# A change to a kernel

A Trainium2 kernel in Tile for eight cores. Each change is traced through the code before it is run; then its result is given, and at the end why.

## The inputs

From the reference program:

~~~python
kernel_name = 'mk_perceiver_d1_seqx_r2_476550'
~~~

The reference program's inputs, by name, type and shape, before any split over the cores:

~~~text
x: bfloat16 [1, 512, 512]
ctx_1024: bfloat16 [1, 8192, 512]
L0_xattn_in_proj_weight: bfloat16 [1536, 512]
L0_xattn_in_proj_bias: bfloat16 [1536]
L0_xattn_out_proj_weight: bfloat16 [512, 512]
L0_xattn_out_proj_bias: bfloat16 [512]
L0_attn_in_proj_weight: bfloat16 [1536, 512]
L0_attn_in_proj_bias: bfloat16 [1536]
L0_attn_out_proj_weight: bfloat16 [512, 512]
L0_attn_out_proj_bias: bfloat16 [512]
L0_ffn_W_gate: bfloat16 [512, 8]
L0_ffn_W_in: bfloat16 [8, 512, 2048]
L0_ffn_b_in: bfloat16 [8, 2048]
L0_ffn_W_out: bfloat16 [8, 2048, 512]
L0_ffn_b_out: bfloat16 [8, 512]
~~~

## The kernel

This version passes the check below.

~~~python
from concourse import mybir
import concourse.bass as bass
F32 = mybir.dt.float32
BF = mybir.dt.bfloat16
I32 = mybir.dt.int32
U32 = mybir.dt.uint32
AF = mybir.ActivationFunctionType
OP = mybir.AluOpType
AX = mybir.AxisListType
PSUM = bass.MemoryType.PSUM
GROUPS = [list(range(8))]
SCALE = 1.0 / float(32.0 ** 0.5)
EPS = 1e-5
BIG = 4096.0
def input_shard_spec():
    return {}
def kernel(tc, ins, outs):
    nc = tc.nc
    V, A, G, T, S = nc.vector, nc.scalar, nc.gpsimd, nc.tensor, nc.sync
    xw = ins["L0_xattn_in_proj_weight"]
    xb = ins["L0_xattn_in_proj_bias"]
    ctx = ins["ctx_1024"][0]
    x_in = ins["x"][0]
    with (
        tc.tile_pool(name="cst", bufs=1) as cst,
        tc.tile_pool(name="wk", bufs=2) as wk,
        tc.tile_pool(name="ps", bufs=1, space=PSUM) as ps,
    ):
        def psS():
            return ps.tile([128, 3, 512], F32, tag="S", name="S", bufs=2)
        def psM():
            return ps.tile([128, 512], F32, tag="M", name="M", bufs=1)
        def psMb():
            return ps.tile([128, 8, 128], BF, tag="M", name="Mb", bufs=1)
        iotaJ = cst.tile([128, 128], F32, name="iotaJ")
        G.iota(iotaJ[:], [[1, 128]], base=0, channel_multiplier=0, allow_small_or_imprecise_dtypes=True)
        iotaP = cst.tile([128, 1], F32, name="iotaP")
        G.iota(iotaP[:], [[0, 1]], base=0, channel_multiplier=1, allow_small_or_imprecise_dtypes=True)
        mhalf = cst.tile([128, 1], F32, name="mhalf")
        G.memset(mhalf[:], -0.5)
        onesb = cst.tile([128, 128], BF, name="onesb")
        V.memset(onesb[:], 1.0)
        Vaug = cst.tile([128, 8, 16, 33], BF, name="Vaug")
        G.memset(Vaug[:, :, :, 32:33], 1.0)
        pay = [cst.tile([128, 532], BF, name=f"pay{q}") for q in range(4)]
        for q in range(4):
            G.memset(pay[q][:, 528:532], 0.0)
        xs = cst.tile([128, 4, 512], BF, name="xs")
        A.dma_start(out=xs[:, 0], in_=x_in[0:128, :])
        A.dma_start(out=xs[:, 1], in_=x_in[128:256, :])
        bqk = cst.tile([128, 2, 4], BF, name="bqk")
        A.dma_start(out=bqk[:], in_=xb[0:1024].rearrange("(s c p) -> p s c", p=128, s=2), allow_slow_non_contiguous=True)
        WkT = cst.tile([128, 4, 512], BF, name="WkT")
        WqT = cst.tile([128, 4, 512], BF, name="WqT")
        WvT = cst.tile([128, 4, 512], BF, name="WvT")
        cT = cst.tile([128, 4, 1024], BF, name="cT")
        S.dma_start_transpose(WkT[:, :, 0:128], xw[512:640, :])
        pid_s = S.partition_id()
        pid_v = V.partition_id()
        S.dma_start_transpose(cT[:, :, 0:512], ctx[bass.ds(pid_s * 1024, 512), :])
        S.dma_start_transpose(WqT[:, :, 0:128], xw[0:128, :])
        S.dma_start_transpose(cT[:, :, 512:1024], ctx[bass.ds(pid_s * 1024 + 512, 512), :])
        S.dma_start_transpose(WvT[:], xw[1024:1536, :])
        S.dma_start_transpose(WkT[:, :, 128:512], xw[640:1024, :])
        S.dma_start_transpose(WqT[:, :, 128:512], xw[128:512, :])
        bv_bc = cst.tile([128, 512], BF, name="bv_bc")
        A.dma_start(out=bv_bc[:], in_=xb[1024:1536].unsqueeze(0).to_broadcast([128, 512]))
        A.dma_start(out=xs[:, 2:4], in_=x_in[256:512, :].rearrange("(t p) e -> p t e", p=128))
        WoT = cst.tile([128, 4, 512], BF, name="WoT")
        S.dma_start_transpose(WoT[:], ins["L0_xattn_out_proj_weight"][:, :])
        Wo2T = cst.tile([128, 4, 512], BF, name="Wo2T")
        S.dma_start_transpose(Wo2T[:], ins["L0_attn_out_proj_weight"][:, :])
        Wv2 = cst.tile([128, 4, 512], BF, name="Wv2")
        aw = ins["L0_attn_in_proj_weight"].rearrange("(c j t d) e -> t j d c e", t=3, d=32, j=4)[2]
        ab = ins["L0_attn_in_proj_bias"].rearrange("(c j t d) -> t j d c", t=3, d=32, j=4)[2]
        bv2 = cst.tile([128, 4], BF, name="bv2")
        for j in range(4):
            A.dma_start(out=Wv2[32 * j:32 * j + 32, :], in_=aw[j])
            A.dma_start(out=bv2[32 * j:32 * j + 32, :], in_=ab[j], allow_slow_non_contiguous=True)
        rows = cst.tile([1, 3, 512], BF, name="rows")
        A.dma_start(out=rows[:, 0], in_=ins["L0_xattn_out_proj_bias"][:].unsqueeze(0))
        A.dma_start(out=rows[:, 1], in_=ins["L0_attn_out_proj_bias"][:].unsqueeze(0))
        Wg = cst.tile([128, 4, 8], BF, name="Wg")
        A.dma_start(out=Wg[:], in_=ins["L0_ffn_W_gate"].rearrange("(c p) e -> p c e", p=128))
        S.dma_start(out=rows[:, 2], in_=ins["L0_ffn_b_out"][bass.ds(pid_s, 1), :])
        b_in = cst.tile([128, 16], BF, name="b_in")
        S.dma_start(out=b_in[:], in_=ins["L0_ffn_b_in"][bass.ds(pid_s, 1), :].rearrange("o (m p) -> p (o m)", p=128), allow_slow_non_contiguous=True)
        Win = cst.tile([128, 4, 2048], BF, name="Win")
        S.dma_start(out=Win[:], in_=ins["L0_ffn_W_in"][bass.ds(pid_s, 1)].rearrange("o (c p) m -> p (o c) m", p=128))
        Wout = cst.tile([128, 16, 512], BF, name="Wout")
        S.dma_start(out=Wout[:], in_=ins["L0_ffn_W_out"][bass.ds(pid_s, 1)].rearrange("o (m p) d -> p (o m) d", p=128))
        ident = cst.tile([128, 128], BF, name="ident")
        V.tensor_scalar(ident[:], iotaJ[:], iotaP[:], None, OP.is_equal)
        tri = cst.tile([128, 128], BF, name="tri")
        V.tensor_scalar(tri[:], iotaJ[:], iotaP[:], None, OP.is_gt)
        def rsqrt(var, n):
            v = wk.tile([128, n], F32, name="rs_v", tag=f"rs_v{n}")
            V.tensor_scalar(v[:], var, EPS, None, OP.add)
            yi = wk.tile([128, n], I32, name="rs_i", tag=f"rs_i{n}")
            V.tensor_scalar(yi[:], v[:].bitcast(I32), -0.5, float(0x5F3759DF), OP.mult, OP.add)
            y = yi[:].bitcast(F32)
            for _ in range(2):
                t = wk.tile([128, n], F32, name="rs_t", tag=f"rs_t{n}")
                if n == 1:
                    V.scalar_tensor_tensor(t[:], y, v[:], y, OP.mult, OP.mult)
                else:
                    V.tensor_tensor(t[:], y, y, OP.mult)
                    V.tensor_tensor(t[:], t[:], v[:], OP.mult)
                V.tensor_scalar(t[:], t[:], -0.5, 1.5, OP.mult, OP.add)
                y2 = wk.tile([128, n], F32, name="rs_y", tag=f"rs_y{n}", bufs=3)
                V.tensor_tensor(y2[:], y, t[:], OP.mult)
                y = y2[:]
            return y
        def layernorm(dst, src, pool=False):
            st = wk.tile([128, 6], F32, name="bn_s", bufs=4)
            V.bn_stats(st[:], src)
            mv = wk.tile([128, 2], F32, name="bn_m", bufs=4)
            V.bn_aggr(mv[:], st[:])
            if pool:
                ve = wk.tile([128, 1], F32, name="bn_e", bufs=4)
                V.tensor_scalar(ve[:], mv[:, 1:2], EPS, None, OP.add)
                rt = wk.tile([128, 1], F32, name="bn_r", bufs=4)
                G.tensor_tensor(rt[:], ve[:], mhalf[:], OP.pow)
                r = rt[:]
            else:
                r = rsqrt(mv[:, 1:2], 1)
            V.tensor_scalar(dst, src, mv[:, 0:1], r, OP.subtract, OP.mult)
        def transpose4(src, name, eng=None):
            pt = psMb()
            for c in range(4):
                T.transpose(pt[:, c], src[:, c * 128:(c + 1) * 128], ident[:])
            dst = wk.tile([128, 4, 128], BF, name=name)
            V.tensor_copy(dst[:], pt[:, 0:4])
            return dst
        xnT = cst.tile([128, 4, 512], BF, name="xnT")
        KT = cst.tile([128, 4, 1024], BF, name="KT")
        QT = cst.tile([128, 4, 512], BF, name="QT")
        xn = {}
        def ln_x(t):
            xn[t] = wk.tile([128, 512], BF, name="xn", bufs=4)
            layernorm(xn[t][:], xs[:, t], pool=True)
        def tr_x(t):
            pt = psMb()
            for c in range(4):
                T.transpose(pt[:, c], xn[t][:, c * 128:(c + 1) * 128], ident[:])
            V.tensor_copy(xnT[:, :, t * 128:(t + 1) * 128], pt[:, 0:4])
        def k_proj(g, n):
            m = psM()
            for c in range(4):
                T.matmul(m[:], lhsT=WkT[:, c, g * 128:(g + 1) * 128], rhs=cT[:, c, n * 512:(n + 1) * 512], start=(c == 0), stop=(c == 3))
            V.tensor_scalar(KT[:, g, n * 512:(n + 1) * 512], m[:], bqk[:, 1, g:g + 1], None, OP.add)
        def q_proj(g, p):
            m = psM()
            for c in range(4):
                T.matmul(m[:, 0:256], lhsT=WqT[:, c, g * 128:(g + 1) * 128], rhs=xnT[:, c, p * 256:(p + 1) * 256], start=(c == 0), stop=(c == 3))
            V.tensor_scalar(QT[:, g, p * 256:(p + 1) * 256], m[:, 0:256], bqk[:, 0, g:g + 1], None, OP.add)
        def v_proj(g, n):
            m = psM()
            for k in range(4):
                kt = n * 4 + k
                for c in range(4):
                    T.matmul(m[:, k * 128:(k + 1) * 128], lhsT=cT[:, c, kt * 128:(kt + 1) * 128], rhs=WvT[:, c, g * 128:(g + 1) * 128], start=(c == 0), stop=(c == 3))
            V.tensor_tensor(Vaug[:, n * 4:n * 4 + 4, 4 * g:4 * g + 4, 0:32], m[:].rearrange("p (k h d) -> p k h d", d=32, h=4),
                            bv_bc[:, g * 128:(g + 1) * 128].rearrange("p (h d) -> p h d", d=32).unsqueeze(1).to_broadcast([128, 4, 4, 32]), OP.add)
        banks = [(qb, g, hf, j) for g in range(4) for qb in (0, 1) for hf in range(2) for j in range(4)]
        banks += [(qb, g, hf, j) for qb in (2, 3) for g in range(4) for hf in range(2) for j in range(4)]
        units = [banks[i:i + 3] for i in range(0, 128, 3)]
        accs = {}
        last_exp = [None]
        def emit_qk(u):
            s = psS()
            n = len(units[u])
            for kt in range(4):
                for b, (qb, g, hf, j) in enumerate(units[u]):
                    k0 = (hf * 4 + kt) * 128
                    T.matmul(s[:, b, kt * 128:(kt + 1) * 128], lhsT=KT[32 * j:32 * j + 32, g, k0:k0 + 128],
                             rhs=QT[32 * j:32 * j + 32, g, qb * 128:(qb + 1) * 128], start=True, stop=True)
            p = wk.tile([128, 3, 512], BF, name="P", bufs=4)
            last_exp[0] = A.activation(p[:, 0:n], s[:, 0:n], AF.Exp, scale=SCALE)
            return p
        def emit_av(p, b, bank):
            qb, g, hf, j = bank
            if hf == 0 and j == 0:
                accs[qb, g] = ps.tile([128, 132], F32, tag="acc", name="acc", bufs=1)
            ac = accs[qb, g]
            for kt in range(4):
                T.matmul(ac[:, j * 33:(j + 1) * 33], lhsT=p[:, b, kt * 128:(kt + 1) * 128], rhs=Vaug[:, hf * 4 + kt, 4 * g + j, :],
                         start=(hf == 0 and kt == 0), stop=(hf == 1 and kt == 3), skip_group_check=True)
            if hf == 1 and j == 3:
                V.tensor_copy(pay[qb][:, g * 132:(g + 1) * 132], ac[:])
                if g == 3:
                    gather_partials(qb)
                return True
            return False
        parts = {}
        def gather_partials(qb):
            every = wk.tile([128, 8, 532], BF, name="parts", tag="parts", bufs=3)
            with tc.collective(replica_groups=GROUPS, shared_outs=[every[:]], sems=1) as cc:
                (r,) = cc.sems
                n = cc.remote_dma_broadcast_einops(every[:], pay[qb][:], remote_sem=r, repeat="R p f -> S p R f")
                cc.wait_inc(r, n, acquire=[every[:]])
            parts[qb] = every
        WcT = cst.tile([128, 4, 512], BF, name="WcT")
        bc = cst.tile([1, 512], BF, name="bc")
        def w_comb(ec):
            m = psM()
            for c in range(4):
                T.matmul(m[:], lhsT=Wv2[:, c, ec * 128:(ec + 1) * 128], rhs=Wo2T[:, c, :], start=(c == 0), stop=(c == 3))
            V.tensor_copy(WcT[:, ec, :], m[:])
        def b_comb():
            m = psM()
            for c in range(4):
                T.matmul(m[0:1, :], lhsT=bv2[:, c:c + 1], rhs=Wo2T[:, c, :], start=(c == 0), stop=(c == 3))
            V.tensor_tensor(bc[:], m[0:1, :], rows[:, 1], OP.add)
        x2 = cst.tile([128, 4, 512], F32, name="x2")
        x2n = cst.tile([128, 4, 512], BF, name="x2n")
        posm = cst.tile([128, 4, 8], F32, name="posm")
        comb = cst.tile([128, 4, 8], F32, name="comb")
        mask = cst.tile([128, 4, 8], BF, name="mask")
        sel = cst.tile([128, 4, 128], BF, name="sel")
        def proj512(dst_m, lT, W, brow):
            for c in range(4):
                T.matmul(dst_m[:], lhsT=lT[:, c, :], rhs=W[:, c, :], start=(c == 0), stop=False)
            T.matmul(dst_m[:], lhsT=onesb[0:1, :], rhs=brow, start=False, stop=True)
        def chain(qb):
            pt = parts[qb]
            t1 = wk.tile([128, 4, 532], BF, name="t1", bufs=1)
            V.tensor_tensor(t1[:], pt[:, 0:4], pt[:, 4:8], OP.add)
            t2 = wk.tile([128, 2, 532], BF, name="t2", bufs=1)
            V.tensor_tensor(t2[:], t1[:, 0:2], t1[:, 2:4], OP.add)
            t3 = wk.tile([128, 532], F32, name="t3", bufs=1)
            V.tensor_tensor(t3[:], t2[:, 0], t2[:, 1], OP.add)
            hv = t3[:, 0:528].rearrange("p (h d) -> p h d", d=33)
            rl = wk.tile([128, 16, 1], F32, name="rl")
            V.reciprocal(rl[:], hv[:, :, 32:33])
            on = wk.tile([128, 512], BF, name="on")
            V.tensor_tensor(on[:].rearrange("p (h d) -> p h d", d=32), hv[:, :, 0:32], rl[:].to_broadcast([128, 16, 32]), OP.mult)
            oT = transpose4(on, "oT")
            yield 1
            m = psM()
            proj512(m, oT, WoT, rows[:, 0])
            x1 = wk.tile([128, 512], F32, name="x1")
            V.tensor_tensor(x1[:], m[:], xs[:, qb], OP.add)
            x1n = wk.tile([128, 512], BF, name="x1n")
            layernorm(x1n[:], x1[:], pool=(qb == 3))
            yield 4
            x1T = transpose4(x1n, "x1T")
            yield 1
            m = psM()
            proj512(m, x1T, WcT, bc[:])
            V.tensor_tensor(x2[:, qb], m[:], x1[:], OP.add)
            layernorm(x2n[:, qb], x2[:, qb], pool=(qb == 3))
            yield 4
            x2T = transpose4(x2n[:, qb], "x2T")
            yield 1
            m = psM()
            for c in range(4):
                T.matmul(m[:, 0:8], lhsT=x2T[:, c, :], rhs=Wg[:, c, :], start=(c == 0), stop=(c == 3))
            lg = wk.tile([128, 8], F32, name="lg")
            V.tensor_copy(lg[:], m[:, 0:8])
            mx = wk.tile([128, 8], F32, name="mx")
            V.max(mx[:], lg[:])
            mi = wk.tile([128, 8], U32, name="mi")
            V.max_index(mi[:], mx[:], lg[:])
            mf = wk.tile([128, 2], F32, name="mf")
            V.tensor_copy(mf[:], mi[:, 0:2])
            d = wk.tile([128, 1], F32, name="d")
            V.tensor_tensor(d[:], mx[:, 0:1], mx[:, 1:2], OP.subtract)
            th = wk.tile([128, 1], F32, name="th")
            A.activation(th[:], d[:], AF.Tanh, scale=0.5)
            w = wk.tile([128, 2], F32, name="w")
            V.tensor_scalar(w[:, 0:1], th[:], 0.5, 0.5, OP.mult, OP.add)
            V.tensor_scalar(w[:, 1:2], th[:], -0.5, 0.5, OP.mult, OP.add)
            oh0 = wk.tile([128, 8], F32, name="oh0")
            oh1 = wk.tile([128, 8], F32, name="oh1")
            V.tensor_scalar(oh0[:], iotaJ[:, 0:8], mf[:, 0:1], None, OP.is_equal)
            V.tensor_scalar(oh1[:], iotaJ[:, 0:8], mf[:, 1:2], None, OP.is_equal)
            V.tensor_tensor(mask[:, qb], oh0[:], oh1[:], OP.add)
            V.tensor_scalar(oh0[:], oh0[:], w[:, 0:1], None, OP.mult)
            V.scalar_tensor_tensor(comb[:, qb], oh1[:], w[:, 1:2], oh0[:], OP.mult, OP.add)
            yield 3
            second = qb % 2 == 1
            m = psM()
            T.matmul(m[:, 0:8], lhsT=tri[:], rhs=mask[:, qb], start=True, stop=not second)
            if second:
                T.matmul(m[:, 0:8], lhsT=onesb[:], rhs=mask[:, qb - 1], start=False, stop=True)
            off = wk.tile([128, 8], F32, name="off")
            V.tensor_scalar(off[:], mask[:, qb], -BIG, BIG, OP.mult, OP.add)
            V.tensor_tensor(posm[:, qb], m[:, 0:8], off[:], OP.add)
            V.tensor_scalar(sel[:, qb], iotaJ[:], posm[:, qb, bass.ds(pid_v, 1)], None, OP.is_equal)
        yall = {}
        def moe(sb):
            qa = 2 * sb
            m = psM()
            for c in range(4):
                for t in range(2):
                    T.matmul(m[:, c * 128:(c + 1) * 128], lhsT=x2n[:, qa + t, c * 128:(c + 1) * 128], rhs=sel[:, qa + t], start=(t == 0), stop=(t == 1))
            xg = wk.tile([128, 4, 128], BF, name="xg")
            V.tensor_copy(xg[:], m[:].rearrange("p (c j) -> p c j", c=4))
            hp = wk.tile([128, 16, 128], BF, name="hp", bufs=1)
            h = wk.tile([128, 16, 128], BF, name="h", bufs=1)
            for half in range(2):
                s = psS()
                for i in range(8):
                    mt = half * 8 + i
                    for c in range(4):
                        T.matmul(s[:, i // 4, (i % 4) * 128:(i % 4 + 1) * 128], lhsT=Win[:, c, mt * 128:(mt + 1) * 128], rhs=xg[:, c, :], start=(c == 0), stop=(c == 3))
                V.tensor_tensor(hp[:, half * 8:half * 8 + 8], s[:, 0:2].rearrange("p a (b j) -> p (a b) j", j=128),
                                b_in[:, half * 8:half * 8 + 8].unsqueeze(2).to_broadcast([128, 8, 128]), OP.add)
                gi = A.activation(h[:, half * 8:half * 8 + 8], hp[:, half * 8:half * 8 + 8], AF.Gelu)
                tc.add_manual_dep(gi.ins, last_exp[0].ins.name, mybir.DependencyInfo(mybir.DependencyClass.NoSync, mybir.DependencyReason.DATA), reason="act table")
            m = psM()
            for mt in range(16):
                T.matmul(m[:], lhsT=h[:, mt, :], rhs=Wout[:, mt, :], start=(mt == 0), stop=False)
            T.matmul(m[:], lhsT=onesb[0:1, :], rhs=rows[:, 2], start=False, stop=True)
            yp = wk.tile([128, 512], BF, name="yp")
            V.tensor_copy(yp[:], m[:])
            every = wk.tile([128, 8, 512], BF, name="yall", tag="parts", bufs=3)
            with tc.collective(replica_groups=GROUPS, shared_outs=[every[:]], sems=1) as cc:
                (r,) = cc.sems
                n = cc.remote_dma_broadcast_einops(every[:], yp[:], remote_sem=r, repeat="R p f -> S p R f")
                cc.wait_inc(r, n, acquire=[every[:]])
            yall[sb] = every
        selT = {}
        def sel_T(qb):
            sw = wk.tile([128, 8, 128], BF, name="sw", bufs=1)
            for e in range(8):
                V.tensor_scalar(sw[:, e], iotaJ[:], posm[:, qb, e:e + 1], comb[:, qb, e:e + 1], OP.is_equal, OP.mult)
            pt = psMb()
            for e in range(8):
                T.transpose(pt[:, e], sw[:, e], ident[:])
            st = wk.tile([128, 8, 128], BF, name="st")
            V.tensor_copy(st[:], pt[:])
            selT[qb] = st
        def final(qb):
            m = psM()
            for e in range(8):
                T.matmul(m[:], lhsT=selT[qb][:, e, :], rhs=yall[qb // 2][:, e, :], start=(e == 0), stop=(e == 7))
            r = wk.tile([128, 512], BF, name="res")
            V.tensor_tensor(r[:], m[:], x2[:, qb], OP.add)
            S.dma_start(out=outs[0][0][qb * 128:(qb + 1) * 128, :], in_=r[:])
        nu = len(units)
        fill = {}
        def at(step, fn, *args):
            while step in fill and len(fill[step]) >= 1:
                step += 1
            fill.setdefault(step, []).append((fn, args))
        at(0, v_proj, 0, 0)
        at(1, v_proj, 0, 1)
        for g in (1, 2, 3):
            b0 = {1: 2, 2: 6, 3: 11}[g]
            at(b0, k_proj, g, 0)
            at(b0, q_proj, g, 0)
            at(b0, k_proj, g, 1)
            at(b0 + 2, v_proj, g, 0)
            at(b0 + 2, v_proj, g, 1)
        for t in (2, 3):
            at(17, tr_x, t)
        for g in range(4):
            at(17, q_proj, g, 1)
        for ec in range(4):
            at(20, w_comb, ec)
        at(20, b_comb)
        chains = []
        for q, st in ((0, 25), (1, 27), (2, 37)):
            chains.append([st, q, chain(q)])
        with tc.manual_schedule(engines={mybir.EngineType.PE}):
            for t in range(2):
                ln_x(t)
            k_proj(0, 0)
            tr_x(0)
            tr_x(1)
            q_proj(0, 0)
            k_proj(0, 1)
            for t in range(2, 4):
                ln_x(t)
            ptile = {}
            for u in range(nu + 2):
                if u < nu:
                    ptile[u] = emit_qk(u)
                rest = []
                if u >= 2:
                    todo = list(enumerate(units[u - 2]))
                    while todo:
                        b, bank = todo.pop(0)
                        if emit_av(ptile[u - 2], b, bank):
                            break
                    rest = todo
                for fn, args in fill.get(u, []):
                    fn(*args)
                for c in chains:
                    if u >= c[0] and c[2] is not None:
                        try:
                            c[0] = u + next(c[2])
                        except StopIteration:
                            c[2] = None
                for b, bank in rest:
                    emit_av(ptile[u - 2], b, bank)
        for c in chains:
            if c[2] is not None:
                for _ in c[2]:
                    pass
        moe(0)
        sel_T(0)
        for _ in chain(3):
            pass
        sel_T(1)
        moe(1)
        final(0)
        final(1)
        sel_T(2)
        sel_T(3)
        final(2)
        final(3)
~~~

## The check

Each version is built for the chip and then run in the instruction-level simulator with its race detector on. The run must end, and the outputs must be finite and agree with the reference within bounds. A version can fail by a data race, a semaphore race, a deadlock, NaN or inf, wrong values, a read of memory that it has not written, or a refusal by the build. The simulator fills memory that was never written with NaN and refuses most reads of bytes that still belong to an earlier tile. Tile gives a tile its slot at its first write; tiles of one tag take their slots in the order in which the code first writes them, while other ready work may be reordered; a deadlock over slots is found when the kernel is built.

## Change 1, to the kernel above

~~~diff
--- before.py
+++ after.py
@@ -7,6 +7,7 @@
 AF = mybir.ActivationFunctionType
 OP = mybir.AluOpType
 AX = mybir.AxisListType
+ET = mybir.EngineType
 PSUM = bass.MemoryType.PSUM
 GROUPS = [list(range(8))]
 SCALE = 1.0 / float(32.0 ** 0.5)
@@ -18,7 +19,7 @@
     nc = tc.nc
     V, A, G, T, S = nc.vector, nc.scalar, nc.gpsimd, nc.tensor, nc.sync
     xw = ins["L0_xattn_in_proj_weight"]
-    xb = ins["L0_xattn_in_proj_bias"]
+    xbias = ins["L0_xattn_in_proj_bias"]
     ctx = ins["ctx_1024"][0]
     x_in = ins["x"][0]
     with (
@@ -32,6 +33,8 @@
             return ps.tile([128, 512], F32, tag="M", name="M", bufs=1)
         def psMb():
             return ps.tile([128, 8, 128], BF, tag="M", name="Mb", bufs=1)
+        def psA():
+            return ps.tile([128, 512], F32, tag="acc", name="acc", bufs=1)
         iotaJ = cst.tile([128, 128], F32, name="iotaJ")
         G.iota(iotaJ[:], [[1, 128]], base=0, channel_multiplier=0, allow_small_or_imprecise_dtypes=True)
         iotaP = cst.tile([128, 1], F32, name="iotaP")
@@ -46,53 +49,61 @@
         for q in range(4):
             G.memset(pay[q][:, 528:532], 0.0)
         xs = cst.tile([128, 4, 512], BF, name="xs")
-        A.dma_start(out=xs[:, 0], in_=x_in[0:128, :])
-        A.dma_start(out=xs[:, 1], in_=x_in[128:256, :])
-        bqk = cst.tile([128, 2, 4], BF, name="bqk")
-        A.dma_start(out=bqk[:], in_=xb[0:1024].rearrange("(s c p) -> p s c", p=128, s=2), allow_slow_non_contiguous=True)
         WkT = cst.tile([128, 4, 512], BF, name="WkT")
         WqT = cst.tile([128, 4, 512], BF, name="WqT")
         WvT = cst.tile([128, 4, 512], BF, name="WvT")
         cT = cst.tile([128, 4, 1024], BF, name="cT")
-        S.dma_start_transpose(WkT[:, :, 0:128], xw[512:640, :])
-        pid_s = S.partition_id()
+        bqk = cst.tile([128, 2, 4], BF, name="bqk")
+        bv_bc = cst.tile([128, 512], BF, name="bv_bc")
+        with tc.manual_schedule(engines={ET.SP, ET.Activation}):
+            S.dma_start_transpose(WkT[:, :, 0:128], xw[512:640, :])
+            A.dma_start(out=xs[:, 0], in_=x_in[0:128, :])
+            S.dma_start_transpose(WqT[:, :, 0:128], xw[0:128, :])
+            A.dma_start(out=xs[:, 1], in_=x_in[128:256, :])
+            pid_s = S.partition_id()
+            S.dma_start_transpose(cT[:, :, 0:512], ctx[bass.ds(pid_s * 1024, 512), :])
+            A.dma_start(out=bqk[:], in_=xbias[0:1024].rearrange("(s c p) -> p s c", p=128, s=2), allow_slow_non_contiguous=True)
+            S.dma_start_transpose(cT[:, :, 512:1024], ctx[bass.ds(pid_s * 1024 + 512, 512), :])
+            A.dma_start(out=xs[:, 2:4], in_=x_in[256:512, :].rearrange("(t p) e -> p t e", p=128))
+            A.dma_start(out=bv_bc[:], in_=xbias[1024:1536].unsqueeze(0).to_broadcast([128, 512]))
+            dmy = cst.tile([1, 1], F32, name="dmy")
+            A.activation(dmy[:], onesb[0:1, 0:1], AF.Exp)
+            S.dma_start_transpose(WvT[:], xw[1024:1536, :])
+            S.dma_start_transpose(WkT[:, :, 128:512], xw[640:1024, :])
+            S.dma_start_transpose(WqT[:, :, 128:512], xw[128:512, :])
+            Wo2Tr = cst.tile([128, 4, 64], BF, name="Wo2Tr")
+            S.dma_start_transpose(Wo2Tr[:], ins["L0_attn_out_proj_weight"][bass.ds(pid_s * 64, 64), :])
+            xT = wk.tile([128, 4, 512], BF, name="xT", tag="bigB", bufs=1)
+            S.dma_start_transpose(xT[:], x_in[:, :])
+            WoT = cst.tile([128, 4, 512], BF, name="WoT")
+            S.dma_start_transpose(WoT[:], ins["L0_xattn_out_proj_weight"][:, :])
+            Wv2 = cst.tile([128, 4, 512], BF, name="Wv2")
+            aw = ins["L0_attn_in_proj_weight"].rearrange("(c j t d) e -> t j d c e", t=3, d=32, j=4)[2]
+            ab = ins["L0_attn_in_proj_bias"].rearrange("(c j t d) -> t j d c", t=3, d=32, j=4)[2]
+            bv2 = cst.tile([128, 4], BF, name="bv2")
+            for j in range(4):
+                S.dma_start(out=Wv2[32 * j:32 * j + 32, :], in_=aw[j])
+            bo_col = cst.tile([128, 4], BF, name="bo_col")
+            S.dma_start(out=bo_col[:], in_=ins["L0_xattn_out_proj_bias"].rearrange("(c p) -> p c", p=128), allow_slow_non_contiguous=True)
+            Won = wk.tile([128, 4, 512], BF, name="Won", tag="bigA", bufs=1)
+            S.dma_start(out=Won[:], in_=ins["L0_xattn_out_proj_weight"].rearrange("(c p) h -> p c h", p=128))
+            for j in range(4):
+                S.dma_start(out=bv2[32 * j:32 * j + 32, :], in_=ab[j], allow_slow_non_contiguous=True)
+            bo2r = cst.tile([1, 64], BF, name="bo2r")
+            S.dma_start(out=bo2r[:], in_=ins["L0_attn_out_proj_bias"][bass.ds(pid_s * 64, 64)].unsqueeze(0))
+            bo_row = cst.tile([1, 512], BF, name="bo_row")
+            S.dma_start(out=bo_row[:], in_=ins["L0_xattn_out_proj_bias"][:].unsqueeze(0))
+            Wg = cst.tile([128, 4, 8], BF, name="Wg")
+            S.dma_start(out=Wg[:], in_=ins["L0_ffn_W_gate"].rearrange("(c p) e -> p c e", p=128))
+            rowb = cst.tile([1, 512], BF, name="rowb")
+            S.dma_start(out=rowb[:], in_=ins["L0_ffn_b_out"][bass.ds(pid_s, 1), :])
+            b_in = cst.tile([128, 16], BF, name="b_in")
+            S.dma_start(out=b_in[:], in_=ins["L0_ffn_b_in"][bass.ds(pid_s, 1), :].rearrange("o (m p) -> p (o m)", p=128), allow_slow_non_contiguous=True)
+            Win = cst.tile([128, 4, 2048], BF, name="Win")
+            S.dma_start(out=Win[:], in_=ins["L0_ffn_W_in"][bass.ds(pid_s, 1)].rearrange("o (c p) m -> p (o c) m", p=128))
+            Wout = cst.tile([128, 16, 512], BF, name="Wout")
+            S.dma_start(out=Wout[:], in_=ins["L0_ffn_W_out"][bass.ds(pid_s, 1)].rearrange("o (m p) d -> p (o m) d", p=128))
         pid_v = V.partition_id()
-        S.dma_start_transpose(cT[:, :, 0:512], ctx[bass.ds(pid_s * 1024, 512), :])
-        S.dma_start_transpose(WqT[:, :, 0:128], xw[0:128, :])
-        S.dma_start_transpose(cT[:, :, 512:1024], ctx[bass.ds(pid_s * 1024 + 512, 512), :])
-        S.dma_start_transpose(WvT[:], xw[1024:1536, :])
-        S.dma_start_transpose(WkT[:, :, 128:512], xw[640:1024, :])
-        S.dma_start_transpose(WqT[:, :, 128:512], xw[128:512, :])
-        bv_bc = cst.tile([128, 512], BF, name="bv_bc")
-        A.dma_start(out=bv_bc[:], in_=xb[1024:1536].unsqueeze(0).to_broadcast([128, 512]))
-        A.dma_start(out=xs[:, 2:4], in_=x_in[256:512, :].rearrange("(t p) e -> p t e", p=128))
-        WoT = cst.tile([128, 4, 512], BF, name="WoT")
-        S.dma_start_transpose(WoT[:], ins["L0_xattn_out_proj_weight"][:, :])
-        Wo2T = cst.tile([128, 4, 512], BF, name="Wo2T")
-        S.dma_start_transpose(Wo2T[:], ins["L0_attn_out_proj_weight"][:, :])
-        Wv2 = cst.tile([128, 4, 512], BF, name="Wv2")
-        aw = ins["L0_attn_in_proj_weight"].rearrange("(c j t d) e -> t j d c e", t=3, d=32, j=4)[2]
-        ab = ins["L0_attn_in_proj_bias"].rearrange("(c j t d) -> t j d c", t=3, d=32, j=4)[2]
-        bv2 = cst.tile([128, 4], BF, name="bv2")
-        for j in range(4):
-            A.dma_start(out=Wv2[32 * j:32 * j + 32, :], in_=aw[j])
-            A.dma_start(out=bv2[32 * j:32 * j + 32, :], in_=ab[j], allow_slow_non_contiguous=True)
-        rows = cst.tile([1, 3, 512], BF, name="rows")
-        A.dma_start(out=rows[:, 0], in_=ins["L0_xattn_out_proj_bias"][:].unsqueeze(0))
-        A.dma_start(out=rows[:, 1], in_=ins["L0_attn_out_proj_bias"][:].unsqueeze(0))
-        Wg = cst.tile([128, 4, 8], BF, name="Wg")
-        A.dma_start(out=Wg[:], in_=ins["L0_ffn_W_gate"].rearrange("(c p) e -> p c e", p=128))
-        S.dma_start(out=rows[:, 2], in_=ins["L0_ffn_b_out"][bass.ds(pid_s, 1), :])
-        b_in = cst.tile([128, 16], BF, name="b_in")
-        S.dma_start(out=b_in[:], in_=ins["L0_ffn_b_in"][bass.ds(pid_s, 1), :].rearrange("o (m p) -> p (o m)", p=128), allow_slow_non_contiguous=True)
-        Win = cst.tile([128, 4, 2048], BF, name="Win")
-        S.dma_start(out=Win[:], in_=ins["L0_ffn_W_in"][bass.ds(pid_s, 1)].rearrange("o (c p) m -> p (o c) m", p=128))
-        Wout = cst.tile([128, 16, 512], BF, name="Wout")
-        S.dma_start(out=Wout[:], in_=ins["L0_ffn_W_out"][bass.ds(pid_s, 1)].rearrange("o (m p) d -> p (o m) d", p=128))
-        ident = cst.tile([128, 128], BF, name="ident")
-        V.tensor_scalar(ident[:], iotaJ[:], iotaP[:], None, OP.is_equal)
-        tri = cst.tile([128, 128], BF, name="tri")
-        V.tensor_scalar(tri[:], iotaJ[:], iotaP[:], None, OP.is_gt)
         def rsqrt(var, n):
             v = wk.tile([128, n], F32, name="rs_v", tag=f"rs_v{n}")
             V.tensor_scalar(v[:], var, EPS, None, OP.add)
@@ -181,13 +192,15 @@
         def emit_av(p, b, bank):
             qb, g, hf, j = bank
             if hf == 0 and j == 0:
-                accs[qb, g] = ps.tile([128, 132], F32, tag="acc", name="acc", bufs=1)
+                accs[qb, g] = psA()
             ac = accs[qb, g]
             for kt in range(4):
                 T.matmul(ac[:, j * 33:(j + 1) * 33], lhsT=p[:, b, kt * 128:(kt + 1) * 128], rhs=Vaug[:, hf * 4 + kt, 4 * g + j, :],
                          start=(hf == 0 and kt == 0), stop=(hf == 1 and kt == 3), skip_group_check=True)
             if hf == 1 and j == 3:
-                V.tensor_copy(pay[qb][:, g * 132:(g + 1) * 132], ac[:])
+                av = ac[:, 0:132].rearrange("p (h d) -> p h d", d=33)
+                V.tensor_copy(pay[qb][:, g * 128:(g + 1) * 128].rearrange("p (h d) -> p h d", d=32), av[:, :, 0:32])
+                V.tensor_copy(pay[qb][:, 512 + 4 * g:516 + 4 * g], av[:, :, 32])
                 if g == 3:
                     gather_partials(qb)
                 return True
@@ -200,56 +213,102 @@
                 n = cc.remote_dma_broadcast_einops(every[:], pay[qb][:], remote_sem=r, repeat="R p f -> S p R f")
                 cc.wait_inc(r, n, acquire=[every[:]])
             parts[qb] = every
-        WcT = cst.tile([128, 4, 512], BF, name="WcT")
-        bc = cst.tile([1, 512], BF, name="bc")
-        def w_comb(ec):
-            m = psM()
-            for c in range(4):
-                T.matmul(m[:], lhsT=Wv2[:, c, ec * 128:(ec + 1) * 128], rhs=Wo2T[:, c, :], start=(c == 0), stop=(c == 3))
-            V.tensor_copy(WcT[:, ec, :], m[:])
-        def b_comb():
-            m = psM()
-            for c in range(4):
-                T.matmul(m[0:1, :], lhsT=bv2[:, c:c + 1], rhs=Wo2T[:, c, :], start=(c == 0), stop=(c == 3))
-            V.tensor_tensor(bc[:], m[0:1, :], rows[:, 1], OP.add)
+        payW = cst.tile([128, 9, 64], BF, name="payW")
+        WcTr = cst.tile([128, 4, 64], BF, name="WcTr")
+        allW = cst.tile([128, 8, 9, 64], BF, name="allW")
+        def center_v():
+            for c in range(4):
+                st = wk.tile([128, 6], F32, name="bn_s", bufs=4)
+                V.bn_stats(st[:], Wv2[:, c])
+                mv = wk.tile([128, 2], F32, name="bn_m", bufs=4)
+                V.bn_aggr(mv[:], st[:])
+                V.tensor_scalar(Wv2[:, c], Wv2[:, c], mv[:, 0:1], None, OP.subtract)
+                G.tensor_scalar(xT[:, c], xT[:, c], bo_f[:, c:c + 1], None, OP.add)
+        def w_comb():
+            m = psM()
+            for ec in range(4):
+                for c in range(4):
+                    T.matmul(m[:, ec * 64:(ec + 1) * 64], lhsT=Wv2[:, c, ec * 128:(ec + 1) * 128], rhs=Wo2Tr[:, c, :], start=(c == 0), stop=(c == 3))
+            for c in range(4):
+                T.matmul(m[:, 256:320], lhsT=bv2[:, c:c + 1].to_broadcast([128, 128]), rhs=Wo2Tr[:, c, :], start=(c == 0), stop=False)
+            T.matmul(m[:, 256:320], lhsT=onesb[0:1, :], rhs=bo2r[:], start=False, stop=True)
+            V.tensor_copy(WcTr[:], m[:, 0:256].rearrange("p (c f) -> p c f", f=64))
+            V.tensor_copy(payW[:, 8], m[:, 256:320])
+        def g_comb():
+            m = psM()
+            for hc in range(4):
+                for c in range(4):
+                    T.matmul(m[:, hc * 64:(hc + 1) * 64], lhsT=Won[:, c, hc * 128:(hc + 1) * 128], rhs=WcTr[:, c, :], start=(c == 0), stop=(c == 3))
+            for t in range(4):
+                for c in range(4):
+                    T.matmul(m[:, 256 + t * 64:256 + (t + 1) * 64], lhsT=xT[:, c, t * 128:(t + 1) * 128], rhs=WcTr[:, c, :], start=(c == 0), stop=(c == 3))
+            V.tensor_copy(payW[:, 0:8], m[:].rearrange("p (c f) -> p c f", f=64))
+            with tc.collective(replica_groups=GROUPS, shared_outs=[allW[:]], sems=1) as cc:
+                (r,) = cc.sems
+                n = cc.remote_dma_broadcast_einops(allW[:], payW[:], remote_sem=r, repeat="R p a f -> S p R a f")
+                cc.wait_inc(r, n, acquire=[allW[:]])
         x2 = cst.tile([128, 4, 512], F32, name="x2")
         x2n = cst.tile([128, 4, 512], BF, name="x2n")
         posm = cst.tile([128, 4, 8], F32, name="posm")
         comb = cst.tile([128, 4, 8], F32, name="comb")
         mask = cst.tile([128, 4, 8], BF, name="mask")
         sel = cst.tile([128, 4, 128], BF, name="sel")
-        def proj512(dst_m, lT, W, brow):
-            for c in range(4):
-                T.matmul(dst_m[:], lhsT=lT[:, c, :], rhs=W[:, c, :], start=(c == 0), stop=False)
-            T.matmul(dst_m[:], lhsT=onesb[0:1, :], rhs=brow, start=False, stop=True)
         def chain(qb):
+            pool = qb == 3
             pt = parts[qb]
-            t1 = wk.tile([128, 4, 532], BF, name="t1", bufs=1)
-            V.tensor_tensor(t1[:], pt[:, 0:4], pt[:, 4:8], OP.add)
-            t2 = wk.tile([128, 2, 532], BF, name="t2", bufs=1)
-            V.tensor_tensor(t2[:], t1[:, 0:2], t1[:, 2:4], OP.add)
-            t3 = wk.tile([128, 532], F32, name="t3", bufs=1)
-            V.tensor_tensor(t3[:], t2[:, 0], t2[:, 1], OP.add)
-            hv = t3[:, 0:528].rearrange("p (h d) -> p h d", d=33)
-            rl = wk.tile([128, 16, 1], F32, name="rl")
-            V.reciprocal(rl[:], hv[:, :, 32:33])
-            on = wk.tile([128, 512], BF, name="on")
-            V.tensor_tensor(on[:].rearrange("p (h d) -> p h d", d=32), hv[:, :, 0:32], rl[:].to_broadcast([128, 16, 32]), OP.mult)
-            oT = transpose4(on, "oT")
+            ls = wk.tile([128, 16], F32, name="ls")
+            V.tensor_reduce(ls[:], pt[:, :, 512:528].rearrange("p r h -> p h r"), AX.X, OP.add)
+            rl = wk.tile([128, 16], F32, name="rl")
+            V.reciprocal(rl[:], ls[:])
+            rh = wk.tile([128, 2, 512], BF, name="rh", bufs=1)
+            rv = [rh[:, i].rearrange("p (h d) -> p h d", d=32) for i in range(2)]
+            rlb = rl[:].unsqueeze(2).to_broadcast([128, 16, 32])
+            V.tensor_copy(rv[0], rlb)
+            V.tensor_tensor(rv[1], rlb, rv[0], OP.subtract)
+            m = psM()
+            for c in range(4):
+                for i in range(2):
+                    T.matmul(m[:, c * 128:(c + 1) * 128], lhsT=rh[:, i, c * 128:(c + 1) * 128], rhs=ident[:], start=(i == 0), stop=(i == 1))
+            lb = wk.tile([128, 512], F32, name="lb", bufs=1)
+            V.tensor_copy(lb[:], m[:])
             yield 1
             m = psM()
-            proj512(m, oT, WoT, rows[:, 0])
-            x1 = wk.tile([128, 512], F32, name="x1")
+            for c in range(4):
+                for r in range(8):
+                    T.matmul(m[:, c * 128:(c + 1) * 128], lhsT=pt[:, r, c * 128:(c + 1) * 128], rhs=ident[:], start=(r == 0), stop=(r == 7))
+                if c == 1:
+                    yield 1
+            oT = wk.tile([128, 4, 128], BF, name="oT")
+            V.tensor_tensor(oT[:].rearrange("p c q -> p (c q)"), m[:], lb[:], OP.mult)
+            yield 1
+            m = psM()
+            for c in range(4):
+                T.matmul(m[:], lhsT=oT[:, c, :], rhs=WoT[:, c, :], start=(c == 0), stop=False)
+            T.matmul(m[:], lhsT=onesb[0:1, :], rhs=bo_row[:], start=False, stop=True)
+            x1 = wk.tile([128, 512], F32, name="x1", bufs=1)
             V.tensor_tensor(x1[:], m[:], xs[:, qb], OP.add)
-            x1n = wk.tile([128, 512], BF, name="x1n")
-            layernorm(x1n[:], x1[:], pool=(qb == 3))
-            yield 4
-            x1T = transpose4(x1n, "x1T")
+            st = wk.tile([128, 6], F32, name="bn_s", bufs=4)
+            V.bn_stats(st[:], x1[:])
+            mv = wk.tile([128, 2], F32, name="bn_m", bufs=4)
+            V.bn_aggr(mv[:], st[:])
+            x1b = wk.tile([128, 512], F32, name="x1b", bufs=1)
+            G.tensor_tensor(x1b[:].rearrange("p (r f) -> p r f", f=64), x1[:].rearrange("p (r f) -> p r f", f=64), allW[:, :, 8, :], OP.add)
+            if pool:
+                ve = wk.tile([128, 1], F32, name="bn_e", bufs=4)
+                V.tensor_scalar(ve[:], mv[:, 1:2], EPS, None, OP.add)
+                rt = wk.tile([128, 1], F32, name="bn_r", bufs=4)
+                G.tensor_tensor(rt[:], ve[:], mhalf[:], OP.pow)
+                r1 = rt[:]
+            else:
+                r1 = rsqrt(mv[:, 1:2], 1)
             yield 1
             m = psM()
-            proj512(m, x1T, WcT, bc[:])
-            V.tensor_tensor(x2[:, qb], m[:], x1[:], OP.add)
-            layernorm(x2n[:, qb], x2[:, qb], pool=(qb == 3))
+            for c in range(4):
+                T.matmul(m[:], lhsT=oT[:, c, :], rhs=allW[:, :, c, :], start=(c == 0), stop=(c == 3))
+            u = wk.tile([128, 512], F32, name="u", bufs=1)
+            V.tensor_tensor(u[:].rearrange("p (r f) -> p r f", f=64), m[:].rearrange("p (r f) -> p r f", f=64), allW[:, :, 4 + qb, :], OP.add)
+            V.scalar_tensor_tensor(x2[:, qb], u[:], r1, x1b[:], OP.mult, OP.add)
+            layernorm(x2n[:, qb], x2[:, qb], pool=pool)
             yield 4
             x2T = transpose4(x2n[:, qb], "x2T")
             yield 1
@@ -297,8 +356,8 @@
                     T.matmul(m[:, c * 128:(c + 1) * 128], lhsT=x2n[:, qa + t, c * 128:(c + 1) * 128], rhs=sel[:, qa + t], start=(t == 0), stop=(t == 1))
             xg = wk.tile([128, 4, 128], BF, name="xg")
             V.tensor_copy(xg[:], m[:].rearrange("p (c j) -> p c j", c=4))
-            hp = wk.tile([128, 16, 128], BF, name="hp", bufs=1)
-            h = wk.tile([128, 16, 128], BF, name="h", bufs=1)
+            hp = wk.tile([128, 16, 128], BF, name="hp", tag="bigA", bufs=1)
+            h = wk.tile([128, 16, 128], BF, name="h", tag="bigB", bufs=1)
             for half in range(2):
                 s = psS()
                 for i in range(8):
@@ -312,7 +371,7 @@
             m = psM()
             for mt in range(16):
                 T.matmul(m[:], lhsT=h[:, mt, :], rhs=Wout[:, mt, :], start=(mt == 0), stop=False)
-            T.matmul(m[:], lhsT=onesb[0:1, :], rhs=rows[:, 2], start=False, stop=True)
+            T.matmul(m[:], lhsT=onesb[0:1, :], rhs=rowb[:], start=False, stop=True)
             yp = wk.tile([128, 512], BF, name="yp")
             V.tensor_copy(yp[:], m[:])
             every = wk.tile([128, 8, 512], BF, name="yall", tag="parts", bufs=3)
@@ -358,25 +417,70 @@
             at(17, tr_x, t)
         for g in range(4):
             at(17, q_proj, g, 1)
-        for ec in range(4):
-            at(20, w_comb, ec)
-        at(20, b_comb)
+        at(19, w_comb)
+        at(20, g_comb)
         chains = []
-        for q, st in ((0, 25), (1, 27), (2, 37)):
+        for q, st in ((0, 28), (1, 30), (2, 39)):
             chains.append([st, q, chain(q)])
-        with tc.manual_schedule(engines={mybir.EngineType.PE}):
+        bqf = cst.tile([128, 2, 4], F32, name="bqf")
+        bo_f = cst.tile([128, 4], F32, name="bo_f")
+        ident = cst.tile([128, 128], BF, name="ident")
+        tri = cst.tile([128, 128], BF, name="tri")
+        with tc.manual_schedule(engines={ET.PE, ET.DVE, ET.Activation}):
+            V.tensor_scalar(ident[:], iotaJ[:], iotaP[:], None, OP.is_equal)
+            V.tensor_scalar(tri[:], iotaJ[:], iotaP[:], None, OP.is_gt)
+            wrm = psA()
+            for i in range(40):
+                T.matmul(wrm[:, 0:128], lhsT=onesb[:], rhs=onesb[:], start=True, stop=True)
+            rr = []
+            for t in range(4):
+                xn[t] = wk.tile([128, 512], BF, name="xn", bufs=4)
+            def ln_stats(t):
+                st = wk.tile([128, 6], F32, name="bn_s", bufs=4)
+                V.bn_stats(st[:], xs[:, t])
+                mv = wk.tile([128, 2], F32, name="bn_m", bufs=4)
+                V.bn_aggr(mv[:], st[:])
+                ve = wk.tile([128, 1], F32, name="bn_e", bufs=4)
+                V.tensor_scalar(ve[:], mv[:, 1:2], EPS, None, OP.add)
+                rt = wk.tile([128, 1], F32, name="bn_r", bufs=4)
+                G.tensor_tensor(rt[:], ve[:], mhalf[:], OP.pow)
+                rr.append((mv, rt))
+            def ln_app(t):
+                V.tensor_scalar(xn[t][:], xs[:, t], rr[t][0][:, 0:1], rr[t][1][:], OP.subtract, OP.mult)
+            ln_stats(0)
+            ln_stats(1)
+            V.tensor_copy(bqf[:], bqk[:])
+            ln_app(0)
+            ln_app(1)
             for t in range(2):
-                ln_x(t)
-            k_proj(0, 0)
-            tr_x(0)
-            tr_x(1)
-            q_proj(0, 0)
-            k_proj(0, 1)
-            for t in range(2, 4):
-                ln_x(t)
-            ptile = {}
+                pt = ps.tile([128, 8, 128], BF, tag="M" if t == 0 else "acc", name="Mb", bufs=1)
+                for c in range(4):
+                    T.transpose(pt[:, c], xn[t][:, c * 128:(c + 1) * 128], ident[:])
+                V.tensor_copy(xnT[:, :, t * 128:(t + 1) * 128], pt[:, 0:4])
+            s0 = psS()
+            for c in range(4):
+                T.matmul(s0[:, 0, 0:256], lhsT=WqT[:, c, 0:128], rhs=xnT[:, c, 0:256], start=(c == 0), stop=(c == 3))
+            V.tensor_scalar(QT[:, 0, 0:256], s0[:, 0, 0:256], bqf[:, 0, 0:1], None, OP.add)
+            for n in range(2):
+                for c in range(4):
+                    T.matmul(s0[:, 1 + n], lhsT=WkT[:, c, 0:128], rhs=cT[:, c, n * 512:(n + 1) * 512], start=(c == 0), stop=(c == 3))
+                if n == 0:
+                    A.activation(KT[:, 0, 0:256], s0[:, 1, 0:256], AF.Identity, bias=bqf[:, 1, 0:1])
+                    V.tensor_scalar(KT[:, 0, 256:512], s0[:, 1, 256:512], bqf[:, 1, 0:1], None, OP.add)
+                    ptile0 = emit_qk(0)
+                else:
+                    V.tensor_scalar(KT[:, 0, 512:1024], s0[:, 2], bqf[:, 1, 0:1], None, OP.add)
+            ln_stats(2)
+            ln_stats(3)
+            ln_app(2)
+            ln_app(3)
+        with tc.manual_schedule(engines={ET.PE}):
+            V.tensor_copy(bo_f[:], bo_col[:])
+            ptile = {0: ptile0}
             for u in range(nu + 2):
-                if u < nu:
+                if u == 10:
+                    center_v()
+                if 0 < u < nu:
                     ptile[u] = emit_qk(u)
                 rest = []
                 if u >= 2:
~~~

### Trace

1. Diff, in order.
 - `ET` alias added; `xb` renamed `xbias`.
 - `psA()` is added: one PSUM bank, tag "acc", bufs=1.
 - Loads are regrouped on SP and Activation under `tc.manual_schedule`. `Wo2Tr`, `xT` (tag "bigB"), `Won` (tag "bigA"), `bo_col`, `bo2r`, `bo_row` and `rowb` are new; `rows` and `Wo2T` go.
 - `emit_av` changes the layout of `pay`: 512 values, then 16 sums.
 - `center_v`, new `w_comb` and `g_comb` are added, with a collective into `allW`.
 - `chain` is rewritten, with new yields around tag "M".
 - `hp` and `h` move to "bigA" and "bigB".
 - Fill and chain start steps change; the prologue is manual on PE, DVE and Activation.

2. PSUM space. Tag "S" is 3 banks times 2 slots = 6, "M" is 1 and "acc" is 1, so 8 banks. The `Mb` tile under "acc" is 8 x 128 x 2 = 2048 bytes, exactly one bank. The total is full but legal.

3. Names. `rows[:, 2]` becomes `rowb[:]`, `rows[:, 0]` becomes `bo_row`, and `rows[:, 1]` becomes the 64-column `bo2r`. `bo_f` is named inside `center_v` before its assignment in the text, but the call comes at `u == 10`, after `V.tensor_copy(bo_f[:], bo_col[:])`. Every renamed read has a writer.

4. Payload layout. `pay[qb][:, g * 128:(g + 1) * 128]` for g=0..3 covers 0..511; `512 + 4 * g:516 + 4 * g` covers 512..527; the memset covers 528..531. The broadcast therefore reads only written columns. In `chain`, `pt[:, :, 512:528]` are the row sums, and head 4g+j sits at column 32(4g+j), so reciprocal and value agree by head.

5. Prologue. Does `s0` stall anything? `s0` takes one slot of "S" and `emit_qk(0)` the other. `units[0]` holds (0,0,0,0), (0,0,0,1), (0,0,0,2), so it reads KT columns 0..511 and QT columns 0..127. KT 0..255 comes from Activation and 256..511 from DVE, both before `emit_qk(0)`. The n=1 matmuls follow on PE without needing a new slot. `emit_qk(1)` needs a free "S" slot; the `s0` slot is freed after `V.tensor_scalar(KT[:, 0, 512:1024], ...)`, which depends only on work written earlier. "acc" goes `wrm`, then the second `Mb`, then `accs[0, 0]`, each finished before the next. This closes.

6. "bigA" and "bigB". `Won` and `xT` are last read in `g_comb`; `hp` and `h` are first written in `moe(0)`, after the unit loop. Each is 4 KiB per partition. No cycle arises here.

7. Fills. `at` puts one call per step. 0 and 1 hold `v_proj` for group 0; g=1 takes 2..6; g=2 takes 7, 8, 9, 10, 11; g=3 takes 12..16; `tr_x` takes 17, 18; `q_proj` takes 19..22; `w_comb` moves to 23 and `g_comb` to 24. No fill touches "M" after step 24. `center_v` at 10 precedes both, and each fill finishes its "M" tile within its call.

8. Chain yields against tag "M". The new segment is `m = psM()`, then for c=0 and c=1 eight matmuls each, then `if c == 1: yield 1`, then c=2 and c=3, then `V.tensor_tensor(oT..., m[:], lb[:], OP.mult)`. The tile is half written at that yield, and bufs=1. Question: does any other `psM()` come between? Chain starts are 28, 30 and 39, and the loop runs chains in list order at each u.

9. Chain 0 by hand. u=28: reciprocal segment with `lb`, yield 1. u=29: c=0,1 of the sum, yield 1 with "M" held. u=30: c=2,3 and `oT`, yield 1. Between u=29 and u=30, `emit_qk` uses "S" and `emit_av` uses "acc"; no fill remains. Chain 1 first runs at u=30, after chain 0 in the list. So chain 0's own hold closes.

10. Chain 1 by hand. u=30: its reciprocal segment takes and finishes "M", yield 1. u=31: chain 0 first does its `x1` segment, taking and finishing "M", and yields 1 to 32. Chain 1 then takes "M", writes c=0,1 and yields 1 to 32, still owing c=2,3 and the DVE read.

11. At u=32 chain 0 comes first. It executes `m = psM()` and `T.matmul(m[:], lhsT=oT[:, c, :], rhs=allW[:, :, c, :], ...)`. The only "M" slot belongs to chain 1's tile. That tile is released only after all its accessors, including c=2,3 and the `oT` multiply, which chain 1 emits later in the same u=32 pass.

12. Can PE run chain 1's c=2,3 first? This loop lies inside `with tc.manual_schedule(engines={ET.PE})`, so PE keeps the written order: chain 0's matmul stands ahead of chain 1's c=2 matmuls. Chain 0's matmul waits for the slot; the release waits for chain 1's matmuls; those wait behind chain 0's matmul. The cycle is closed on every schedule. Different columns do not help, because the slot is owned by tile.

13. In the earlier kernel every `psM()` tile was fully written and read before a yield, so interleaving chains never held "M".

14. Remaining places, briefly. `g_comb` finishes each group before starting the next in one bank, so start flags do not cut a sum. The GpSimd additions on `xT` and `x1b` use SBUF only, which the Trainium skill requires, since GpSimd cannot access PSUM. The argument order of `V.tensor_reduce` is not settled by the printed lines.

15. Weighing. The layout, names, PSUM total and prologue close. The half-filled "M" tile held across a yield at u=31, met by chain 0's request at u=32 ahead of it on PE, is certain and is found while slots are assigned. The forecast is a deadlock over the "M" slot when the kernel is built.

Verdict before the run: it deadlocks (chance of passing: 5 in 100).

### Result

The version deadlocked.

~~~text
concourse.bass_interp.DeadlockException: Deadlock detected!
Tile M_1666 (needed by I-1667, InstMatmult from kernel.py::307) is waiting for a slot of tag 'M' (without tag= or offset=, a tile's tag is its name) of pool 'ps' (bufs=1); all of that tag's slots are held by M_1613.
If the tiles on a line above must be live at the same time, raise bufs= for their tag or give some of them another tag.
Core 0, ins I-1668, InstMatmult from kernel.py::307 deadlocked waiting for instruction I-1667, InstMatmult from kernel.py::307 to start in instruction I-1668
Core 0, ins I-1669, InstMatmult from kernel.py::307 deadlocked waiting for instruction I-1668, InstMatmult from kernel.py::307 to start in instruction I-1669
Core 0, ins I-1672, InstTensorTensor from kernel.py::309 deadlocked waiting for instruction I-1670, InstMatmult from kernel.py::307 to complete in instruction I-1672
Core 0, ins I-1673, InstTensorScalarPtr from kernel.py::310 deadlocked waiting for instruction I-1672, InstTensorTensor from kernel.py::309 to complete in instruction I-1673
Core 0, ins I-1675, InstBNStats from kernel.py::127 deadlocked waiting for instruction I-1673, InstTensorScalarPtr from kernel.py::310 to complete in instruction I-1675
Core 0, ins I-1677, InstBNStatsAggregate from kernel.py::129 deadlocked waiting for instruction I-1675, InstBNStats from kernel.py::127 to complete in instruction I-1677
Core 0, ins I-1679, InstTensorScalarPtr from kernel.py::109 deadlocked waiting for instruction I-1677, InstBNStatsAggregate from kernel.py::129 to complete in instruction I-1679
Core 0, ins I-1681, InstTensorScalarPtr from kernel.py::111 deadlocked waiting for instruction I-1679, InstTensorScalarPtr from kernel.py::109 to complete in instruction I-1681
Core 0, ins I-1683, InstTensorScalarPtr from kernels/tile_own_1c7
~~~

## Trying a fix

Steps 10 to 12 found it: M_1666 is chain 0's `allW` product at u=32, and M_1613 is chain 1's half-written sum. Moving chain 1's start from 30 to 31 puts both ends of its hold at steps where chain 0 is idle, and keeps the split.

~~~diff
--- before.py
+++ after.py
@@ -421,5 +421,5 @@
         at(20, g_comb)
         chains = []
-        for q, st in ((0, 28), (1, 30), (2, 39)):
+        for q, st in ((0, 28), (1, 31), (2, 39)):
             chains.append([st, q, chain(q)])
         bqf = cst.tile([128, 2, 4], F32, name="bqf")
~~~

Chain 0 now runs at 28, 29, 30, 31, 32, 36, 37, 40; chain 1 at 31, 32, 33, 34, 35, 39, 40, 43; chain 2 at 39 to 43. The holds 29-30, 32-33 and 40-41 meet no foreign `psM()`: chain 0 precedes chain 1 at 32, and both precede chain 2 at 40. Single-slot `lb`, `x1` and `x1b` are read before reuse. No space is added; a hidden race or numeric fault remains the risk. Chance of passing: 86 in 100.

The patched version passed the check.

The run confirms that moving the start clears the deadlock and that no second fault hid behind it in the simulator; the patched version was not run on a chip. The cause's "both ends of its hold at steps where chain 0 is idle" is false: chain 0 runs at 32, but ahead of chain 1, and is idle at 33. The patch cures the fault and keeps the split; it gives up chain 1's start at 30. The starts stay hand-tuned: another shift can restore the cycle.

## Why change 1 failed

The deciding rule, one live tile per slot of a tag, comes from the message; the PE order comes from the code. In the earlier kernel the same loop was protected because every segment finished its "M" tile before yielding. With the split yield, safety rests on the starts: between a chain's two halves nothing else, chain or fill, may ask for "M". Starts 28, 31 and 39 meet that.

On a chip. The build stops while the instructions are being ordered, so no program exists and nothing reaches a chip.

The trace in hindsight. Steps 10 to 12 hold and decided it. That the holder is chain 1's tile follows from the count of numbers between the two tiles. Fill steps 0 to 24 recount as stated. Step 14 left the argument order of `V.tensor_reduce` open; the patched version keeps that line and passes, so the simulator accepts it. The same pass leaves the payload layout, prologue slots and "bigA"/"bigB" reuse of steps 4 to 6 standing in simulation.

To carry over. When a generator gains a yield between the first and the last access of a tile, step every interleaved generator by hand and check that no request for that tag comes while all its slots are held by tiles with accesses still to come, above all where an engine's order is fixed by hand. With bufs=1 one such tile is enough.
